# A change to a kernel

A Trainium2 kernel in raw Bass. Each change is traced through the code before it is run; then its result is given, and at the end why.

## The inputs

From the reference program:

~~~python
kernel_name = 'mk_decoder_postln_d1_seqx_r8_070c0b'
~~~

The reference program's inputs, by name, type and shape:

~~~text
x: float32 [4, 256, 128]
ctx_512: float32 [4, 64, 64]
L0_attn_key: float32 [4, 128, 128]
L0_attn_value: float32 [4, 128, 128]
L0_attn_time_maa_x: float32 [128]
L0_attn_time_maa_w: float32 [128]
L0_attn_time_maa_k: float32 [128]
L0_attn_time_maa_v: float32 [128]
L0_attn_time_maa_r: float32 [128]
L0_attn_time_maa_w1: float32 [128, 128]
L0_attn_time_maa_w2: float32 [4, 32, 128]
L0_attn_time_decay: float32 [128]
L0_attn_time_decay_w1: float32 [128, 64]
L0_attn_time_decay_w2: float32 [64, 128]
L0_attn_time_faaaa: float32 [2, 64]
L0_attn_W_r: float32 [128, 128]
L0_attn_W_k: float32 [128, 128]
L0_attn_W_v: float32 [128, 128]
L0_attn_W_o: float32 [128, 128]
L0_attn_ln_w: float32 [128]
L0_attn_ln_b: float32 [128]
L0_xattn_Wk: float32 [128, 128]
L0_xattn_bk: float32 [128]
L0_xattn_Wq: float32 [128, 128]
L0_xattn_bq: float32 [128]
L0_xattn_Wv: float32 [128, 128]
L0_xattn_bv: float32 [128]
L0_xattn_Wck: float32 [64, 128]
L0_xattn_bck: float32 [128]
L0_xattn_Wcq: float32 [128, 128]
L0_xattn_bcq: float32 [128]
L0_xattn_Wcv: float32 [64, 128]
L0_xattn_bcv: float32 [128]
L0_xattn_Wp: float32 [128, 128]
L0_xattn_bp: float32 [128]
L0_ffn_Wqkv: float32 [6, 128, 3072]
L0_ffn_q_scale: float32 [6, 64]
L0_ffn_k_scale: float32 [6, 64]
L0_ffn_Wo: float32 [6, 1024, 128]
L0_ffn_ln_g: float32 [6, 128]
L0_ffn_ln_b: float32 [6, 128]
L0_ffn_W1: float32 [6, 128, 682]
L0_ffn_b1: float32 [6, 682]
L0_ffn_W2: float32 [6, 341, 128]
L0_ffn_b2: float32 [6, 128]
~~~

## The kernel

This version passes the check below. Parts that the changes do not touch are left out, as marked.

~~~python
from contextlib import ExitStack
import concourse.bass as bass
from concourse import mybir
F32 = mybir.dt.float32
BF16 = mybir.dt.bfloat16
I32 = mybir.dt.int32
ALU = mybir.AluOpType
ACT = mybir.ActivationFunctionType
AX_X = mybir.AxisListType.X
P = 128
B, T = 4, 256
N = B * T
TILES = T // P
HALF = 512
# ... lines 15 to 17 left out
XH, XD, CTX, CC = 16, 8, 64, 64
XPAD = 32
HG = 4
DEPTH, LH, LD, WIN = 6, 16, 64, 32
PAIRS = LH // 2
SEG = WIN + P
INNER = 341
FC = [(0, 128), (128, 128), (256, 85)]
QK_SCALE = 8.0
# ... lines 27 to 31 left out
        def sb(name, shape, dt=F32):
            return ctx.enter_context(nc.sbuf_tensor(name, shape, dt))
        def sem(name):
            return ctx.enter_context(nc.semaphore(name))
        psum = ctx.enter_context(nc.psum_tensor("psum", [P, 8 * HALF], F32))
        ps = [psum[:, i * HALF:(i + 1) * HALF] for i in range(8)]
        g = {
            "sb": sb, "sem": sem, "ps": ps, "psum": psum, "t": t, "ctx": ctx,
            "ident": sb("identity", [P, P]), "identb": sb("identity_bf16", [P, P], BF16),
            "ones": sb("channel_mean", [P, P]), "blk": sb("head_mean", [P, P]), "eps": sb("epsilons", [P, 4]),
            "X": sb("X", [P, N]), "Z": sb("Z", [P, N]),
# ... lines 43 to 52 left out
def layer_norm(nc, g, name, src, dst, out=None):
    ps = g["ps"]
    with ExitStack() as scope:
        xc = scope.enter_context(nc.sbuf_tensor(f"{name}_xc", [P, N], F32))
        sq = scope.enter_context(nc.sbuf_tensor(f"{name}_sq", [P, N], F32))
# ... lines 58 to 60 left out
        col = [slice(c * HALF, (c + 1) * HALF) for c in range(2)]
# ... lines 62 to 95 left out
def time_mix(nc, g, scope):
    ps, t, sem = g["ps"], g["t"], g["sem"]
    def sb(name, shape, dt=F32):
        return scope.enter_context(nc.sbuf_tensor(f"tm_{name}", shape, dt))
    x = sb("x", [P, N])
    vec = sb("vec", [P, 9])
# ... lines 102 to 109 left out
    V = sb("V", [P, N])
# ... lines 111 to 116 left out
    S = sb("S", [P, 4 * HALF])
    SX = sb("SX", [P, 2 * HALF])
    Y = sb("Y", [P, N])
# ... lines 120 to 123 left out
    col = [slice(c * HALF, (c + 1) * HALF) for c in range(2)]
# ... lines 125 to 155 left out
    def _(dve):
# ... lines 157 to 185 left out
        for lv in range(1, LEVELS):
# ... lines 187 to 196 left out
            nc.vector.tensor_tensor(halves(suf)[:, :, 0, :], halves(suf)[:, :, 0, :],
                                    wv[:, :, 1:2].broadcast_to([P, n, mm]), ALU.mult).then_inc(s["suf"], 1)
            nc.vector.tensor_tensor(halves(pre)[:, :, 1, :], halves(pre)[:, :, 1, :],
                                    wv[:, :, 0:1].broadcast_to([P, n, mm]), ALU.mult).then_inc(s["pre"], 1)
            nxt = bp[1 + (lv - 1) % 2]
            nc.vector.tensor_tensor(nxt[:, :n].rearrange("p (n o) -> p n o", o=1), wv[:, :, 0:1], wv[:, :, 1:2],
                                    ALU.mult).then_inc(s["bpr"], 1)
# ... lines 204 to 206 left out
            nc.vector.tensor_tensor(rp[lv % 2][:, :, :], R2[:, :, :],
                                    pre[:, :].rearrange("p (o n) -> p o n", o=1).broadcast_to([P, RH, N]),
                                    ALU.mult).then_inc(s["rpr"], 1)
            select(lv - 1, lv - 1)
        select(LEVELS - 1, LEVELS - 1)
        for c in range(2):
            dve.wait_ge(s["yev"], c + 1)
            dve.wait_ge(s["mean"], c + 1)
            nc.vector.tensor_tensor(yc[:, col[c]], Y[:, col[c]], ps[c][:, :], ALU.subtract).then_inc(s["centred"], 1)
        for c in range(2):
            dve.wait_ge(s["centred"], c + 1)
            dve.wait_ge(s["rstd"], c + 1)
            nc.vector.tensor_tensor(yc[:, col[c]], yc[:, col[c]], sq[:, col[c]], ALU.mult).then_inc(s["yn"], 1)
            dve.wait_ge(s["yn"], c + 1)
            nc.vector.tensor_scalar(yc[:, col[c]], yc[:, col[c]], vec[:, 7:8], vec[:, 8:9], ALU.mult, ALU.add).then_inc(s["yna"], 1)
        for c in range(2):
            dve.wait_ge(s["ops"], c + 1)
            nc.vector.tensor_tensor(g["Z"][:, col[c]], x[:, col[c]], ps[4 + c][:, :], ALU.add)
    @block.scalar
    def _(act):
        for c in range(2):
            act.wait_ge(s["m1"], c + 1)
            nc.scalar.activation(m[:, col[c]], ps[c][:, :], ACT.Tanh).then_inc(s["mt"], 1)
        for c in range(2):
            act.wait_ge(s["lps"], c + 1)
            nc.scalar.activation(m[0:64, col[c]], ps[c][0:64, :], ACT.Tanh).then_inc(s["lev"], 1)
        for c in range(2):
            act.wait_ge(s["kps"], c + 1)
            nc.scalar.copy(K[:, col[c]], ps[2 + c][:, :]).then_inc(s["kev"], 1)
        for c in range(2):
            act.wait_ge(s["dps"], c + 1)
            nc.scalar.activation(w[:, col[c]], ps[c][:, :], ACT.Exp, bias=vec[:, 5:6]).then_inc(s["dev"], 1)
            act.wait_ge(s["dev"], c + 1)
            nc.scalar.activation(w[:, col[c]], w[:, col[c]], ACT.Exp, scale=-1.0).then_inc(s["wev"], 1)
        for c in range(2):
            act.wait_ge(s["vps"], c + 1)
            nc.scalar.copy(V[:, col[c]], ps[4 + c][:, :]).then_inc(s["vev"], 1)
        act.wait_ge(s["prep"], 1)
        for c in range(2):
            act.wait_ge(s["rps"], c + 1)
            for h in range(RH):
                r = slice(h * RD, (h + 1) * RD)
                nc.scalar.copy(R2[r, h, col[c]], ps[6 + c][r, :]).then_inc(s["rev"], 1)
        nc.scalar.preload_act_table_set(LN_EXP)
        act.wait_ge(s["gps"], LEVELS + 1)
        for c in range(2):
            nc.scalar.copy(SX[:, col[c]], ps[c][:, :]).then_inc(s["xev"], 1)
        for c in range(2):
            act.wait_ge(s["yps"], c + 1)
            nc.scalar.copy(Y[:, col[c]], ps[4 + c][:, :]).then_inc(s["yev"], 1)
        for c in range(2):
            act.wait_ge(s["centred"], c + 1)
            nc.scalar.activation(sq[:, col[c]], yc[:, col[c]], ACT.Square).then_inc(s["squared"], 1)
        for c in range(2):
            act.wait_ge(s["var"], c + 1)
            nc.scalar.activation(sq[:, col[c]], ps[2 + c][:, :], ACT.Ln, bias=g["eps"][:, 1:2]).then_inc(s["logvar"], 1)
        for c in range(2):
            act.wait_ge(s["logvar"], c + 1)
            nc.scalar.activation(sq[:, col[c]], sq[:, col[c]], ACT.Exp, scale=-0.5).then_inc(s["rstd"], 1)
    @block.tensor
    def _(pe):
        pe.wait_ge(s["in"], 64)
        pe.wait_ge(s["xxx"], 1)
        for c in range(2):
            nc.tensor.matmul(ps[c][:, :], W["w1"], yc[:, col[c]], start=True, stop=True).then_inc(s["m1"], 1)
        for f in range(4):
            for c in range(2):
                pe.wait_ge(s["mt"], c + 1 if f else 2)
                q = slice(32 * f, 32 * f + 32)
                nc.tensor.matmul(ps[2 * f + c][:, :], W["w2"][q, :], m[q, col[c]], start=True, stop=True).then_inc(s["m2"], 1)
        pe.wait_ge(s["addx"], 1)
        for c in range(2):
            nc.tensor.matmul(ps[c][0:64, :], dw1, mixed[:, 0, col[c]], start=True, stop=True).then_inc(s["lps"], 1)
        pe.wait_ge(s["addx"], 2)
        for c in range(2):
            nc.tensor.matmul(ps[2 + c][:, :], W["k"], mixed[:, 1, col[c]], start=True, stop=True).then_inc(s["kps"], 1)
        for c in range(2):
            pe.wait_ge(s["lev"], c + 1)
            nc.tensor.matmul(ps[c][:, :], dw2[:, :], m[0:64, col[c]], start=True, stop=True).then_inc(s["dps"], 1)
        pe.wait_ge(s["addx"], 3)
        for c in range(2):
# ... lines 288 to 290 left out
            o.then_inc(s["vps"], 1)
        pe.wait_ge(s["addx"], 4)
        for c in range(2):
            nc.tensor.matmul(ps[6 + c][:, :], W["r"], mixed[:, 3, col[c]], start=True, stop=True).then_inc(s["rps"], 1)
        def scores(step, kk, rr):
            for bi in range(B * TILES):
                tok = slice(bi * P, (bi + 1) * P)
                o = nc.tensor.matmul(ps[4 * (step % 2) + bi // 2][:, (bi % 2) * 2 * P:(bi % 2 + 1) * 2 * P],
                                     kk[:, tok], rr[:, :, tok], start=True, stop=True)
            o.then_inc(s["gps"], 1)
# ... lines 301 to 304 left out
        pe.wait_ge(s["vev"], 2)
# ... lines 306 to 316 left out
        for b in range(B):
# ... lines 318 to 322 left out
        for c in range(2):
            for b in (2 * c, 2 * c + 1):
                for h in range(RH):
                    r = slice(h * RD, (h + 1) * RD)
                    o0 = (b % 2) * T
                    vt = lambda i: V[:, (b * TILES + i) * P + h * RD:(b * TILES + i) * P + (h + 1) * RD]
                    st = lambda i: S[:, ((b * TILES + i) * RH + h) * P:((b * TILES + i) * RH + h + 1) * P]
                    nc.tensor.matmul(ps[4 + c][r, o0:o0 + P], vt(0), st(0), start=True, stop=True)
                    nc.tensor.matmul(ps[4 + c][r, o0 + P:o0 + T], vt(0), SX[:, (b * RH + h) * P:(b * RH + h + 1) * P], start=True, stop=False)
                    o = nc.tensor.matmul(ps[4 + c][r, o0 + P:o0 + T], vt(1), st(1), start=False, stop=True)
            o.then_inc(s["yps"], 1)
        for c in range(2):
            pe.wait_ge(s["yev"], c + 1)
            nc.tensor.matmul(ps[c][:, :], g["blk"][:, :], Y[:, col[c]], start=True, stop=True).then_inc(s["mean"], 1)
        for c in range(2):
            pe.wait_ge(s["squared"], c + 1)
            nc.tensor.matmul(ps[2 + c][:, :], g["blk"][:, :], sq[:, col[c]], start=True, stop=True).then_inc(s["var"], 1)
        for c in range(2):
            pe.wait_ge(s["yna"], c + 1)
            nc.tensor.matmul(ps[4 + c][:, :], W["o"], yc[:, col[c]], start=True, stop=True).then_inc(s["ops"], 1)
def cross_attention(nc, g, scope):
    ps, t, sem, X, Z = g["ps"], g["t"], g["sem"], g["X"], g["Z"]
    ident, identb = g["ident"], g["identb"]
    GROUPS = XH // HG
    VW = XH * XPAD
    SCALE = XD ** -0.5
    def sb(name, shape, dt=F32):
        return scope.enter_context(nc.sbuf_tensor(f"xa_{name}", shape, dt))
    wts = sb("wts", [P, 3 * P + VW + GROUPS * P])
    cw = sb("cw", [CC, P + VW])
    vec = sb("vec", [P, 5])
# ... lines 354 to 542 stand in the diff
    STEPS = DEPTH * B
    def sb(name, shape, dt=F32):
        return scope.enter_context(nc.sbuf_tensor(f"la_{name}", shape, dt))
    Wqkv = sb("Wqkv", [P, PAIRS, 3 * P])
    Wo = sb("Wo", [P, PAIRS, P])
    W1 = sb("W1", [P, 2 * INNER])
    W2 = sb("W2", [P, len(FC), P])
    vec = sb("vec", [P, 9])
    qks = sb("qks", [P, DEPTH, 2, 2 * LD])
    tc = sb("tc", [P, 2, TILES, 2 * P])
    tab = sb("tab", [P, DEPTH * 2 * HALF])
    mask = sb("mask", [P, TILES, 2 * SEG], BF16)
    xs = sb("xs", [P, T])
    V = sb("V", [P, 4, TILES, P])
    t1, t2, sq, qk = ([sb(f"{n}{i}", [P, HALF]) for i in range(2)] for n in ("t1", "t2", "sq", "qk"))
    ss, rn = ([sb(f"{n}{i}", [P, 8]) for i in range(2)] for n in ("ss", "rn"))
    qT = [sb(f"qT{i}", [P, T]) for i in range(2)]
    kz = [sb(f"kz{i}", [P, 2, T]) for i in range(2)]
    pr = [sb(f"pr{i}", [P, TILES * 2 * SEG]) for i in range(2)]
    mx, sm, rc = ([sb(f"{n}{i}", [P, 4]) for i in range(2)] for n in ("mx", "sm", "rc"))
    PT = [sb(f"PT{i}", [P, 2, T]) for i in range(2)]
    PW = [sb(f"PW{i}", [P, 2, WIN]) for i in range(2)]
    OT = sb("OT", [P, PAIRS, T])
    xf, xc, sqf = sb("xf", [P, T]), sb("xc", [P, T]), sb("sqf", [P, T])
    av, gt = sb("av", [P, len(FC), T]), sb("gt", [P, len(FC), T])
    per_pair = ["proj", "t1", "t2", "ss", "ssg", "sq", "vev", "ln", "rn", "rot", "qk", "tr", "tev", "sc", "max", "nmx", "exp",
                "rc", "pn", "pt", "ptev", "pwev", "pv", "otev"]
    per_step = ["xs", "wo", "x1", "xf", "mean", "xc", "sqf", "var", "lnv", "rstd", "xn", "xng", "hg", "av", "gb", "gelu", "hs", "w2", "x2"]
    s = {n: sem(f"la_{n}") for n in per_pair + per_step + ["in", "tabs", "zero", "x0", "wo_in", "ff_in"]}
    w_in = [sem(f"la_wqkv_in{p}") for p in range(PAIRS)]
    block = scope.enter_context(nc.Block())
    banks = g["psum"][:, 0:TILES * HALF].rearrange("p (t c) -> p t c", t=TILES)
    qk_banks, v_banks = banks[:, :, 0:2 * P], banks[:, :, 2 * P:3 * P]
    sc_banks = g["psum"][:, 3 * HALF:5 * HALF].rearrange("p (t c) -> p t c", t=TILES)[:, :, 0:2 * SEG] \
# ... lines 577 to 580 left out
    def run(eng, slot):
        for p in range(PAIRS):
            slot(0, p, lambda d: p >= d, False)
        with eng.Fori(1, STEPS) as j:
            for p in range(PAIRS):
                slot(j, p, lambda d: True, True)
        for p in range(PAIRS):
            slot(STEPS, p, lambda d: p < d, True)
    @block.sync
    def _(sp):
# ... lines 591 to 593 left out
        def load(layer, pair_wait, wo_wait, x2_wait):
# ... lines 595 to 605 left out
            sp.dma_start(vec[:, :], t["la_vec"][layer]).then_inc(s["ff_in"], 16)
# ... lines 607 to 610 left out
    def _(pe):
        pe.wait_ge(s["in"], 48)
        pe.wait_ge(s["zero"], 4)
        def slot(j, p, live, tail):
            k = PAIRS * j + p
            if live(0):
                if p == 0:
                    pe.wait_ge(s["xs"], 2 * j + 2)
                pe.wait_ge(w_in[p], 16 * (j // B) + 16)
                if live(1):
                    pe.wait_ge(s["t2"], k)
                    pe.wait_ge(s["vev"], k)
# ... lines 623 to 625 left out
            if tail and p == 3:
                pe.wait_ge(s["wo_in"], 16 * ((j - 1) // B) + 16)
# ... lines 628 to 631 left out
            if live(1):
                pe.wait_ge(s["qk"], k)
# ... lines 634 to 645 left out
            if live(3):
                pe.wait_ge(s["pn"], k - 2)
# ... lines 648 to 651 left out
                for h in range(2):
                    for i in range(TILES):
                        c0 = (2 * i + h) * SEG + WIN
# ... lines 655 to 657 left out
                o.then_inc(s["pt"], 1)
            if live(1):
                pe.wait_ge(s["tev"], 3 * k)
                if live(2):
                    pe.wait_ge(s["exp"], k - 1)
                qq, kk = qT[(p + 1) % 2], kz[(p + 1) % 2]
# ... lines 664 to 666 left out
                nc.tensor.matmul(seg(ps[4][:, 0:2 * SEG]), qq[:, P:T], kk[:, :, P - WIN:T], start=False, stop=True, skip_group_check=True).then_inc(s["sc"], 1)
            if tail and p == 7:
                pe.wait_ge(s["hs"], j)
# ... lines 670 to 672 left out
            if live(3):
# ... lines 674 to 676 left out
                for h in range(2):
                    r = slice(h * LD, (h + 1) * LD)
                    pt = PT[(p + 1) % 2]
# ... lines 680 to 682 left out
                o.then_inc(s["pv"], 1)
# ... lines 684 to 690 left out
        def hidden(j, c):
            f0, n = FC[c]
            if c == 0:
                pe.wait_ge(s["ff_in"], 48 * ((j - 1) // B) + 48)
# ... lines 695 to 701 left out
    def _(dve):
        nc.vector.tensor_copy(X[:, :], X0[:, :]).then_inc(s["x0"], 1)
        nc.vector.memset(kz[0][:, :, :], 0.0).then_inc(s["zero"], 1)
        nc.vector.memset(kz[1][:, :, :], 0.0).then_inc(s["zero"], 1)
        nc.vector.memset(PW[0][:, :, :], 0.0).then_inc(s["zero"], 1)
        nc.vector.memset(PW[1][:, :, :], 0.0).then_inc(s["zero"], 1)
        nc.vector.memset(gt[:, :, :], 0.0).then_inc(s["zero"], 1)
# ... lines 709 to 726 left out
        def slot(j, p, live, tail):
# ... lines 728 to 730 left out
            if tail and p == 4:
                dve.wait_ge(s["mean"], j)
                nc.vector.tensor_tensor(xc[:, :], xf[:, :], ps[6][:, 0:T], ALU.subtract).then_inc(s["xc"], 1)
# ... lines 734 to 737 left out
            if live(0):
                dve.wait_ge(s["proj"], k + 1)
                if live(2):
                    dve.wait_ge(s["qk"], k - 1)
                tiles = lambda x: x.rearrange("p (t c) -> p t c", t=TILES)
                nc.vector.tensor_tensor(tiles(t1[a][:, :]), qk_banks, tiles(tab[:, bass.ds(j // B * 2 * HALF, HALF)]), ALU.mult).then_inc(s["t1"], 1)
                nc.vector.tensor_tensor(tiles(t2[a][:, :]), qk_banks, tiles(tab[:, bass.ds(j // B * 2 * HALF + HALF, HALF)]), ALU.mult).then_inc(s["t2"], 1)
            if live(0) and p == PAIRS - 1:
                shift_in(xs, X, ((j + 1) % B) * T, s["xs"])
            if live(2):
                dve.wait_ge(s["exp"], k - 1)
                nc.vector.reciprocal(rc[a][:, :], sm[a][:, :]).then_inc(s["rc"], 1)
            if tail and p == 3:
                dve.wait_ge(s["wo"], j)
                nc.vector.tensor_tensor(X[:, bass.ds(off, T)], X[:, bass.ds(off, T)], ps[6][:, 0:T], ALU.add).then_inc(s["x1"], 1)
                dve.wait_ge(s["x1"], j)
                shift_in(xf, X, off, s["xf"])
            if live(3):
                dve.wait_ge(s["pt"], k - 2)
                if live(5):
                    dve.wait_ge(s["pv"], k - 4)
                nc.vector.tensor_copy(PT[(p + 1) % 2][:, :, :].rearrange("p h t -> p (h t)"), ps[5][:, :]).then_inc(s["ptev"], 1)
            if tail and p == 4:
                dve.wait_ge(s["rstd"], j)
                nc.vector.tensor_tensor(xc[:, :], xc[:, :], sqf[:, :], ALU.mult).then_inc(s["xn"], 1)
                dve.wait_ge(s["xn"], j)
                dve.wait_ge(s["ff_in"], 48 * ((j - 1) // B) + 48)
                nc.vector.tensor_scalar(xc[:, :], xc[:, :], vec[:, 7:8], vec[:, 8:9], ALU.mult, ALU.add).then_inc(s["xng"], 1)
            if tail and p == 5:
                values(j, 1)
            if live(0):
                dve.wait_ge(s["sq"], k + 1)
                nc.vector.tensor_reduce(ss[a][:, :], heads(sq[a][:, :]), AX_X, ALU.add).then_inc(s["ss"], 1)
                dve.wait_ge(s["ss"], k + 1)
                nc.vector.tensor_scalar(ss[a][:, :], ss[a][:, :], 1e-24, None, ALU.max).then_inc(s["ssg"], 1)
            if live(1):
                b = (p + 1) % 2
                dve.wait_ge(s["sc"], k)
                nc.vector.tensor_reduce(mx[b][:, :].rearrange("p (t h) -> p t h", t=TILES), sc_banks, AX_X, ALU.max).then_inc(s["max"], 1)
                dve.wait_ge(s["max"], k)
                nc.vector.tensor_scalar(mx[b][:, :], mx[b][:, :], -QK_SCALE, None, ALU.mult).then_inc(s["nmx"], 1)
            if tail and p == 7:
                dve.wait_ge(s["w2"], j)
                nc.vector.scalar_tensor_tensor(X[:, bass.ds(off, T)], ps[6][:, 0:T], vec[:, 6:7], X[:, bass.ds(off, T)],
                                               ALU.add, ALU.add).then_inc(s["x2"], 1)
        def values(j, c):
            n = FC[c][1]
            dve.wait_ge(s["hg"], 3 * (j - 1) + c + 1)
            nc.vector.tensor_scalar(av[0:n, c, :], ps[6][0:n, 0:T], vec[0:n, c:c + 1], None, ALU.add).then_inc(s["av"], 1)
# ... lines 787 to 790 left out
    def _(pool):
        def slot(j, p, live, tail):
            k = PAIRS * j + p
            a = p % 2
            if live(2):
                pool.wait_ge(s["rc"], k - 1)
                nc.gpsimd.tensor_tensor(seg(pr[a][:, :]), seg(pr[a][:, :]), bc(rc[a][:, :], SEG), ALU.mult).then_inc(s["pn"], 1)
            if tail and p == 7:
                pool.wait_ge(s["gelu"], j)
                pool.wait_ge(s["av"], 3 * j)
                nc.gpsimd.tensor_tensor(av[:, :, :], av[:, :, :], gt[:, :, :], ALU.mult).then_inc(s["hs"], 1)
            if live(0):
                pool.wait_ge(s["t2"], k + 1)
                half = lambda x: x[:, :].rearrange("p (h u d) -> p h u d", u=2, d=LD // 2)
                nc.gpsimd.tensor_tensor(half(t1[a]), half(t1[a]), half(t2[a])[:, :, ::-1, :], ALU.add).then_inc(s["rot"], 1)
                pool.wait_ge(s["rot"], k + 1)
                pool.wait_ge(s["rn"], k + 1)
                if live(2):
                    pool.wait_ge(s["tr"], k - 1)
                nc.gpsimd.tensor_tensor(heads(qk[a][:, :]), heads(t1[a][:, :]), bc(rn[a][:, :], LD), ALU.mult).then_inc(s["qk"], 1)
        run(pool, slot)
    @block.scalar
    def _(act):
        act.wait_ge(s["zero"], 6)
        def slot(j, p, live, tail):
            k = PAIRS * j + p
            a = p % 2
            if live(2):
                act.wait_ge(s["nmx"], k - 1)
                if live(4):
                    act.wait_ge(s["pt"], k - 3)
                for i in range(TILES):
                    for h in range(2):
                        n = 2 * i + h
                        o = nc.scalar.activation(pr[a][:, n * SEG:(n + 1) * SEG], ps[3 + i][:, h * SEG:(h + 1) * SEG], ACT.Exp,
                                                 scale=QK_SCALE, bias=mx[a][:, n:n + 1], accum_out=sm[a][:, n:n + 1])
                o.then_inc(s["exp"], 1)
# ... lines 828 to 834 left out
            if live(1):
# ... lines 836 to 839 left out
                nc.scalar.copy(qT[b][:, :], ps[2][:, 0:T]).then_inc(s["tev"], 1)
                for h in range(2):
                    r = slice(h * LD, (h + 1) * LD)
                    nc.scalar.copy(kz[b][r, h, :], ps[2][r, T:]).then_inc(s["tev"], 1)
            if tail and p == 4:
                act.wait_ge(s["var"], j)
                nc.scalar.activation(sqf[:, :], ps[6][:, 0:T], ACT.Ln, bias=eps[:, 0:1]).then_inc(s["lnv"], 1)
                act.wait_ge(s["lnv"], j)
                nc.scalar.activation(sqf[:, :], sqf[:, :], ACT.Exp, scale=-0.5).then_inc(s["rstd"], 1)
            if live(0):
# ... lines 850 to 852 left out
                nc.scalar.activation(sq[a][:, :].rearrange("p (t c) -> p t c", t=TILES), qk_banks, ACT.Square).then_inc(s["sq"], 1)
                if live(4):
                    act.wait_ge(s["pv"], k - 3)
                nc.scalar.copy(V[:, p % 4, :, :], v_banks).then_inc(s["vev"], 1)
            if live(3):
                act.wait_ge(s["pt"], k - 2)
                if live(5):
                    act.wait_ge(s["pv"], k - 4)
                nc.scalar.copy(PW[(p + 1) % 2][96:P, :, :], ps[7][96:P, T:].rearrange("p (h q) -> p h q", h=2)[:, :, 0:WIN]).then_inc(s["pwev"], 1)
            if tail and p == 5:
                gates(j, 1)
            if live(0):
                act.wait_ge(s["ssg"], k + 1)
                nc.scalar.activation(rn[a][:, :], ss[a][:, :], ACT.Ln, scale=SS_SCALE).then_inc(s["ln"], 1)
                act.wait_ge(s["ln"], k + 1)
                nc.scalar.activation(rn[a][:, :], rn[a][:, :], ACT.Exp, scale=-0.5, bias=eps[:, 2:3]).then_inc(s["rn"], 1)
            if tail and p == 6:
                act.wait_ge(s["gb"], 3 * j)
                nc.scalar.activation(gt[:, :, :], gt[:, :, :], ACT.Gelu).then_inc(s["gelu"], 1)
                nc.scalar.preload_act_table_set(LN_EXP)
            if live(3):
                act.wait_ge(s["pv"], k - 2)
                if tail and p == 3:
                    act.wait_ge(s["wo"], j)
                nc.scalar.copy(OT[:, (p - 3) % PAIRS, :], ps[7][:, 0:T]).then_inc(s["otev"], 1)
        def gates(j, c):
            n = FC[c][1]
            act.wait_ge(s["av"], 3 * (j - 1) + c + 1)
            nc.scalar.activation(gt[0:n, c, :], ps[6][0:n, T:2 * T], ACT.Identity, bias=vec[0:n, 3 + c:4 + c]).then_inc(s["gb"], 1)
        run(act, slot)
def _constants():
    import numpy as np
    bf16 = lambda a: (np.ascontiguousarray(a, np.float32).view(np.uint32) >> 16).astype(np.uint16)
    i = np.arange(P)
    c = {"ident": np.eye(P, dtype=np.float32), "identb": bf16(np.eye(P)),
         "ones": np.full((P, P), 1.0 / P, np.float32),
         "blk": np.where(i[:, None] // RD == i[None, :] // RD, 1.0 / RD, 0.0).astype(np.float32)}
    eps = np.zeros((P, 4), np.float32)
    eps[:, 0], eps[:, 1], eps[:, 2] = LN_EPS, GN_EPS, 0.5 * np.log(SS_SCALE)
    c["eps"] = eps
    m = np.zeros((P, LEVELS, P), np.int32)
    src, tgt = i[:, None], i[None, :]
    m[:, 0] = src == tgt
    for lv in range(LEVELS - 1):
        h = 1 << lv
        m[:, lv + 1] = (src // (2 * h) == tgt // (2 * h)) & (src % (2 * h) < h) & (tgt % (2 * h) >= h)
# ... lines 899 to 908 stand in the diff
    for tile in range(TILES):
        mask[:, tile] = np.where(near & (k + tile * P >= 0), 0.0, -BIG)[:, None, :]
    c["la_mask"] = bf16(mask.reshape(P, TILES, 2 * SEG))
    half = np.arange(0, LD, 2, dtype=np.float64)
    pos = np.arange(T, dtype=np.float64)
    freqs = (pos[:, None] * (1.0 / 10000.0 ** (half / LD))[None, :])
    scale = ((half + 0.4 * LD) / (1.4 * LD))[None, :] ** ((pos - T // 2) / (WIN // 2))[:, None]
    tc = np.zeros((2, T, 2, 2, 2, LD // 2))
    for n, sc in enumerate((scale, 1.0 / scale)):
        tc[0, :, n] = (np.cos(freqs) * sc)[:, None, None, :]
        tc[1, :, n, :, 0] = (np.sin(freqs) * sc)[:, None, :]
        tc[1, :, n, :, 1] = -(np.sin(freqs) * sc)[:, None, :]
    c["la_tc"] = tc.reshape(2, TILES, P, 2 * P).transpose(2, 0, 1, 3).astype(np.float32)
    return c
def _layout(a):
    import numpy as np
    f = lambda n: np.asarray(a[n])
    cols = lambda *names: np.stack([f(n).reshape(P) for n in names], 1)
    d = {"xT": f("x").reshape(N, P).T}
    tm = "L0_attn_"
    d["tm_vec"] = cols(*(tm + n for n in ("time_maa_x", "time_maa_w", "time_maa_k", "time_maa_v", "time_maa_r", "time_decay",
                                          "time_faaaa", "ln_w", "ln_b")))
    d["tm_w"] = np.concatenate([f(tm + "time_maa_w1"), f(tm + "time_maa_w2").reshape(P, P), f(tm + "W_r"), f(tm + "W_k"),
                                f(tm + "W_v"), f(tm + "W_o"), f(tm + "time_decay_w1")], 1)
    d["tm_dw2"] = f(tm + "time_decay_w2")
    xa = "L0_xattn_"
    def padded(w):
        out = np.zeros((w.shape[0], XH, XPAD), np.float32)
        out[:, :, :XD] = w.reshape(-1, XH, XD)
        return out.reshape(-1, XH * XPAD)
    wp = padded(f(xa + "Wp").T).T.reshape(XH // HG, P, P).transpose(1, 0, 2).reshape(P, -1)
    d["xa_w"] = np.concatenate([f(xa + "Wq"), f(xa + "Wk"), f(xa + "Wcq"), padded(f(xa + "Wv")), wp], 1)
    d["xa_cw"] = np.concatenate([f(xa + "Wck"), padded(f(xa + "Wcv"))], 1)
    d["xa_vec"] = cols(*(xa + n for n in ("bq", "bk", "bcq", "bck", "bp")))
    d["xa_vb"] = np.broadcast_to(np.stack([padded(f(xa + n)[None])[0] for n in ("bv", "bcv")]), (P, 2, XH * XPAD))
# ... lines 944 to 952 left out
    vec = np.zeros((DEPTH, 9, P), np.float32)
# ... lines 954 to 958 left out
    qk = np.stack([f(la + "q_scale"), f(la + "k_scale")], 1)
# ... lines 960 to 974 left out
~~~

## The check

Each version is built for the chip and then run in the instruction-level simulator with its race detector on. The run must end, and the outputs must be finite and agree with the reference within bounds. A version can fail by a data race, a semaphore race, a deadlock, NaN or inf, wrong values, a read of memory that it has not written, or a refusal by the build. The simulator fills memory that was never written with NaN and refuses most reads of bytes that still belong to an earlier tile.

## Change 1, to the kernel above

~~~diff
--- before.py
+++ after.py
@@ -354,189 +354,259 @@
     vb = sb("vb", [P, 2, VW])
     ctxT = sb("ctxT", [CC, B * P])
     hm = sb("hm", [P, XH])
-    causal = sb("causal", [P, 2, 2 * T], BF16)
+    causal = sb("causal", [P, HG * P], BF16)
     xb = sb("xb", [P, T])
     cb = sb("cb", [CC, P])
-    qT, kT, qcT, kcT = (sb(n, [P, T]) for n in ("qT", "kT", "qcT", "kcT"))
-    kz = sb("kz", [P, XH, T])
-    kcz = sb("kcz", [P, XH, CTX])
-    V = sb("V", [P, TILES, VW])
-    Vc = sb("Vc", [P, XH // 2, 2 * XPAD])
-    Pb = [sb(f"Pb{i}", [P, 4 * HALF]) for i in range(2)]
+    qT, kT, qcT = (sb(n, [P, T]) for n in ("qT", "kT", "qcT"))
+    kcT = sb("kcT", [P, B * CTX])
+    kz = [sb(f"kz{i}", [P, HG, T]) for i in range(2)]
+    kcz = [sb(f"kcz{i}", [P, HG, CTX]) for i in range(2)]
+    V = sb("V", [P, GROUPS, TILES, P])
+    Vc = sb("Vc", [P, GROUPS, 2, 2 * XPAD])
+    Pb = [sb(f"Pb{i}", [P, 4 * HALF]) for i in range(GROUPS)]
     PT = [sb(f"PT{i}", [P, 2 * HALF]) for i in range(2)]
-    mx, sm, rc = (sb(n, [P, 2, 16]) for n in ("mx", "sm", "rc"))
+    mx, sm, rc = (sb(n, [P, GROUPS, 16]) for n in ("mx", "sm", "rc"))
     Y = sb("Y", [P, GROUPS, T])
     Wq, Wk, Wcq = (wts[:, i * P:(i + 1) * P] for i in range(3))
     Wv = wts[:, 3 * P:3 * P + VW]
     Wp = wts[:, 3 * P + VW:].rearrange("p (g c) -> p g c", g=GROUPS)
-    def parts(a):
-        return [(a[:, 0:2 * HALF].rearrange("p (h k) -> p h k", k=T), 0, 4, T),
-                (a[:, 2 * HALF:3 * HALF].rearrange("p (h k) -> p h k", k=P), 4, 8, P),
-                (a[:, 3 * HALF:4 * HALF].rearrange("p (h k) -> p h k", k=CTX), 8, 16, CTX)]
-    def psum_parts():
-        r = lambda b, k: ps[b][:, :].rearrange("p (h k) -> p h k", k=k)
-        return [(r(0, T), 0, 2, T), (r(1, T), 2, 4, T), (r(2, P), 4, 8, P), (r(3, CTX), 8, 16, CTX)]
-    def sbuf_parts(a):
-        r = lambda b, k: a[:, b * HALF:(b + 1) * HALF].rearrange("p (h k) -> p h k", k=k)
-        return [r(0, T), r(1, T), r(2, P), r(3, CTX)]
-    col = lambda a, i, lo, hi, n: a[:, i, lo:hi].rearrange("p (h o) -> p h o", o=1).broadcast_to([P, hi - lo, n])
-    names = ["in", "zero", "xb", "qps", "kps", "qcps", "kcps", "vps", "vcps", "qev", "kev", "qcev", "kcev", "kz", "kcz", "vev", "vcev",
-             "sps", "max", "sub", "exp", "sum", "rc", "pn", "tps", "pev", "yps", "yev", "wps", "res"]
+    BANKS = [(0, 2, T), (2, 4, T), (4, 8, P), (8, 16, CTX)]
+    rows = lambda a, n: a.rearrange("p (h k) -> p h k", k=n)
+    bank_of = lambda a, i: a[:, i * HALF:(i + 1) * HALF]
+    names = ["in", "zero", "xb", "qps", "qcps", "kcps", "kev", "qev", "qcev", "kcev", "kz", "vps", "vev",
+             "sps", "max", "nmx", "exp", "rc", "pn", "tps", "pev", "pv", "yev", "wps", "res"]
     s = {n: sem(f"xa_{n}") for n in names}
     block = scope.enter_context(nc.Block())
+    def run(slot):
+        def over(eng):
+            for u in range(GROUPS):
+                slot(0, u, lambda d: u >= d, False)
+            with eng.Fori(1, B) as b:
+                for u in range(GROUPS):
+                    slot(b, u, lambda d: True, True)
+            for u in range(3):
+                slot(B, u, lambda d: u < d, True)
+        return over
     @block.sync
     def _(sp):
         for dst, src in ((wts[:, :], "xa_w"), (cw[:, :], "xa_cw"), (vec[:, :], "xa_vec"), (vb[:, :, :], "xa_vb"),
-                         (ctxT[:, :], "ctxT"), (hm[:, :], "xa_hm"), (causal[:, :, :], "xa_causal")):
+                         (ctxT[:, :], "ctxT"), (hm[:, :], "xa_hm"), (causal[:, :], "xa_causal")):
             sp.dma_start(dst, t[src]).then_inc(s["in"], 16)
     NIN = 7 * 16
     @block.tensor
     def _(pe):
         pe.wait_ge(s["in"], NIN)
-        def scores(b, u):
-            hs = slice(HG * u, HG * u + HG)
-            if u:
-                pe.wait_ge(s["sub"], GROUPS * b + u)
-            for i in range(2):
-                nc.tensor.matmul(ps[i][:, :], identb[:, :], causal[:, 1, :], start=True, stop=False)
-                nc.tensor.matmul(ps[i][:, :], qT[:, P:T], kz[:, HG * u + 2 * i:HG * u + 2 * i + 2, :], start=False, stop=True)
-            nc.tensor.matmul(ps[2][:, :], identb[:, :], causal[:, 0, :], start=True, stop=False)
-            nc.tensor.matmul(ps[2][:, :], qT[:, 0:P], kz[:, hs, 0:P], start=False, stop=True)
-            for i in range(TILES):
-                o = nc.tensor.matmul(ps[3][:, i * T:(i + 1) * T], qcT[:, i * P:(i + 1) * P], kcz[:, hs, :], start=True, stop=True)
-            o.then_inc(s["sps"], 1)
-        with pe.Fori(0, B) as b:
-            pe.wait_ge(s["xb"], 2 * b + 2)
-            nc.tensor.matmul(ps[1][:, 0:T], Wk, xb[:, :], start=True, stop=True).then_inc(s["kps"], 1)
-            nc.tensor.matmul(ps[0][:, 0:T], Wq, xb[:, :], start=True, stop=True).then_inc(s["qps"], 1)
-            nc.tensor.matmul(ps[3][:, 0:CTX], cw[:, 0:P], cb[:, 0:CTX], start=True, stop=True).then_inc(s["kcps"], 1)
-            nc.tensor.matmul(ps[2][:, 0:T], Wcq, xb[:, :], start=True, stop=True).then_inc(s["qcps"], 1)
-            for i in range(TILES):
-                nc.tensor.matmul(ps[4 + i][:, :], xb[:, i * P:(i + 1) * P], Wv, start=True, stop=True).then_inc(s["vps"], 1)
-            nc.tensor.matmul(ps[6][:, :], cb[:, :], cw[:, P:], start=True, stop=True).then_inc(s["vcps"], 1)
-            pe.wait_ge(s["kz"], 16 * b + 16)
-            pe.wait_ge(s["kcz"], b + 1)
-            pe.wait_ge(s["qev"], b + 1)
-            pe.wait_ge(s["qcev"], b + 1)
-            scores(b, 0)
-            for u in range(GROUPS):
-                if u + 1 < GROUPS:
-                    scores(b, u + 1)
-                p = Pb[u % 2]
-                pe.wait_ge(s["pn"], 3 * GROUPS * b + 3 * (u + 1))
-                for i in range(2):
-                    if u or i:
-                        pe.wait_ge(s["pev"], 2 * (2 * GROUPS * b + 2 * u + i))
-                    else:
-                        pe.wait_ge(s["vev"], 2 * b + 2)
-                    for h in range(2):
-                        hh = 2 * i + h
-                        q1 = hh * T
-                        q0 = 2 * HALF + hh * P
-                        nc.tensor.transpose(ps[4][:, h * T:h * T + P], p[:, q0:q0 + P], ident[:, :])
-                        nc.tensor.transpose(ps[4][:, h * T + P:(h + 1) * T], p[:, q1:q1 + P], ident[:, :])
-                        nc.tensor.transpose(ps[5][:, h * P:(h + 1) * P], p[:, q1 + P:q1 + T], ident[:, :])
-                    for q in range(TILES):
-                        c0 = 3 * HALF + q * T + i * P
-                        o = nc.tensor.transpose(ps[5][:, T + q * P:T + (q + 1) * P], p[:, c0:c0 + P], ident[:, :])
-                    o.then_inc(s["tps"], 1)
-                    pe.wait_ge(s["pev"], 2 * (2 * GROUPS * b + 2 * u + i + 1))
-                    if i == 0:
-                        if u:
-                            pe.wait_ge(s["yev"], GROUPS * b + u)
-                        else:
-                            pe.wait_ge(s["vcev"], 2 * b + 2)
-                    pt = PT[i]
-                    for h in range(2):
-                        hh = 2 * i + h
-                        v = slice((HG * u + hh) * XPAD, (HG * u + hh + 1) * XPAD)
-                        r = slice(XPAD * hh, XPAD * hh + XPAD)
-                        nc.tensor.matmul(ps[6][r, 0:T], V[:, 0, v], pt[:, h * T:(h + 1) * T], start=True, stop=False, skip_group_check=True)
-                        nc.tensor.matmul(ps[6][r, P:T], V[:, 1, v], pt[:, HALF + h * P:HALF + (h + 1) * P], start=False, stop=False, skip_group_check=True)
-                    o = nc.tensor.matmul(ps[6][64 * i:64 * i + 64, 0:T], Vc[:, 2 * u + i, :], pt[:, HALF + T:], start=False, stop=True, skip_group_check=True)
-                o.then_inc(s["yps"], 1)
-            pe.wait_ge(s["yev"], GROUPS * b + GROUPS)
-            for u in range(GROUPS):
-                o = nc.tensor.matmul(ps[7][:, 0:T], Wp[:, u, :], Y[:, u, :], start=(u == 0), stop=(u == GROUPS - 1))
-            o.then_inc(s["wps"], 1)
+        nc.tensor.matmul(ps[6][:, 0:B * CTX], cw[:, 0:P], ctxT[:, :].rearrange("c (b r k) -> c b r k", b=B, r=2)[:, :, 0, :],
+                         start=True, stop=True).then_inc(s["kcps"], 1)
+        pe.wait_ge(s["kcev"], 1)
+        def slot(b, u, live, tail):
+            g = GROUPS * b + u
+            qk = lambda i: scores(g, u, i, live)
+            if live(0) and u == 0:
+                if live(1):
+                    pe.wait_ge(s["vev"], 3 * g)
+                nc.tensor.matmul(ps[7][:, 0:T], Wk, X[:, bass.ds(b * T, T)], start=True, stop=True)
+                nc.tensor.matmul(ps[7][:, T:2 * T], Wq, X[:, bass.ds(b * T, T)], start=True, stop=True).then_inc(s["qps"], 1)
+            if live(2) and u == 0:
+                turned(g, u, 0)
+            if live(0):
+                if u == 0:
+                    pe.wait_ge(s["qev"], b + 1)
+                pe.wait_ge(s["kz"], g + 1)
+                qk(0)
+            if live(2) and u != 0:
+                turned(g, u, 0)
+            if live(0):
+                qk(1)
+                qk(2)
+                if u == 0:
+                    if live(3):
+                        pe.wait_ge(s["yev"], g - 2)
+                    nc.tensor.matmul(ps[6][:, 0:T], Wcq, X[:, bass.ds(b * T, T)], start=True, stop=True).then_inc(s["qcps"], 1)
+            if live(2):
+                turned(g, u, 1)
+            if live(0) and u == 0:
+                pe.wait_ge(s["qcev"], b + 1)
+            if live(2):
+                weighted(g, u, 0, live)
+            if live(0):
+                qk(3)
+                if u == 0:
+                    pe.wait_ge(s["xb"], 2 * b + 2)
+                else:
+                    pe.wait_ge(s["vev"], 3 * g)
+                    if tail and u == 3:
+                        pe.wait_ge(s["res"], b)
+                c = slice(u * P, (u + 1) * P)
+                for i in range(TILES):
+                    nc.tensor.matmul(ps[7][:, i * P:(i + 1) * P], xb[:, i * P:(i + 1) * P], Wv[:, c], start=True, stop=True)
+                nc.tensor.matmul(ps[7][:, 2 * P:3 * P], cb[:, :], cw[:, P + u * P:2 * P + u * P], start=True, stop=True).then_inc(s["vps"], 1)
+            if live(2):
+                weighted(g, u, 1, live)
+            if tail and u == 2:
+                pe.wait_ge(s["yev"], GROUPS * b)
+                pe.wait_ge(s["vev"], (3 * g + 3) if live(0) else 3 * GROUPS * B)
+                for n in range(GROUPS):
+                    o = nc.tensor.matmul(ps[7][:, 0:T], Wp[:, n, :], Y[:, n, :], start=(n == 0), stop=(n == GROUPS - 1))
+                o.then_inc(s["wps"], 1)
+        def scores(g, u, i, live):
+            if live(1):
+                pe.wait_ge(s["exp"], 4 * (g - 1) + i + 1)
+            kk, kc = kz[u % 2], kcz[u % 2]
+            if i < 2:
+                nc.tensor.matmul(ps[i][:, :], qT[:, P:T], kk[:, 2 * i:2 * i + 2, :], start=True, stop=False, skip_group_check=True)
+                nc.tensor.matmul(rows(ps[i][:, :], T)[:, :, P:T], identb[:, :], causal[:, 0:2 * P], start=False, stop=True,
+                                 skip_group_check=True).then_inc(s["sps"], 1)
+            elif i == 2:
+                nc.tensor.matmul(ps[2][:, :], qT[:, 0:P], kk[:, :, 0:P], start=True, stop=False)
+                nc.tensor.matmul(ps[2][:, :], identb[:, :], causal[:, :], start=False, stop=True).then_inc(s["sps"], 1)
+            else:
+                for q in range(TILES):
+                    o = nc.tensor.matmul(ps[3][:, q * T:(q + 1) * T], qcT[:, q * P:(q + 1) * P], kc[:, :, :], start=True, stop=True)
+                o.then_inc(s["sps"], 1)
+        def turned(g, u, i):
+            p = Pb[(u - 2) % GROUPS]
+            n = g - 2
+            pe.wait_ge(s["pn"], 4 * n + 4)
+            if i:
+                pe.wait_ge(s["pev"], 2 * (2 * n + 1))
+            for h in range(2):
+                hh = 2 * i + h
+                q1 = hh * T
+                q0 = 2 * HALF + hh * P
+                nc.tensor.transpose(ps[4][:, h * T:h * T + P], p[:, q0:q0 + P], ident[:, :])
+                nc.tensor.transpose(ps[4][:, h * T + P:(h + 1) * T], p[:, q1:q1 + P], ident[:, :])
+                nc.tensor.transpose(ps[5][:, h * P:(h + 1) * P], p[:, q1 + P:q1 + T], ident[:, :])
+            for q in range(TILES):
+                c0 = 3 * HALF + q * T + i * P
+                o = nc.tensor.transpose(ps[5][:, T + q * P:T + (q + 1) * P], p[:, c0:c0 + P], ident[:, :])
+            o.then_inc(s["tps"], 1)
+        def weighted(g, u, i, live):
+            n = g - 2
+            un = (u - 2) % GROUPS
+            pe.wait_ge(s["pev"], 2 * (2 * n + i + 1))
+            if i == 0:
+                pe.wait_ge(s["vev"], 3 * n + 3)
+                if live(3):
+                    pe.wait_ge(s["yev"], n)
+            pt = PT[i]
+            for h in range(2):
+                hh = 2 * i + h
+                v = slice(hh * XPAD, (hh + 1) * XPAD)
+                nc.tensor.matmul(ps[6][v, 0:T], V[:, un, 0, v], pt[:, h * T:(h + 1) * T], start=True, stop=False, skip_group_check=True)
+                nc.tensor.matmul(ps[6][v, P:T], V[:, un, 1, v], pt[:, HALF + h * P:HALF + (h + 1) * P], start=False, stop=False, skip_group_check=True)
+            nc.tensor.matmul(ps[6][64 * i:64 * i + 64, 0:T], Vc[:, un, i, :], pt[:, HALF + T:], start=False, stop=True,
+                             skip_group_check=True).then_inc(s["pv"], 1)
+        run(slot)(pe)
     @block.vector
     def _(dve):
-        nc.vector.memset(Vc[:, :, :], 0.0).then_inc(s["zero"], 1)
+        nc.vector.memset(Vc[:, :, :, :], 0.0).then_inc(s["zero"], 1)
         dve.wait_ge(s["in"], NIN)
         dve.wait_ge(s["zero"], 1)
-        with dve.Fori(0, B) as b:
-            nc.vector.tensor_copy(xb[:, :], X[:, bass.ds(b * T, T)]).then_inc(s["xb"], 1)
-            nc.vector.tensor_copy(cb[:, :], ctxT[:, bass.ds(b * P, P)]).then_inc(s["xb"], 1)
-            dve.wait_ge(s["kev"], b + 1)
-            for h in range(XH):
-                nc.vector.tensor_scalar(kz[:, h, :], kT[:, :], hm[:, h:h + 1], None, ALU.mult).then_inc(s["kz"], 1)
-            dve.wait_ge(s["kcev"], b + 1)
-            nc.vector.tensor_tensor(kcz[:, :, :], kcT[:, 0:CTX].rearrange("p (o k) -> p o k", o=1).broadcast_to([P, XH, CTX]),
-                                    hm[:, :].rearrange("p (h o) -> p h o", o=1).broadcast_to([P, XH, CTX]), ALU.mult).then_inc(s["kcz"], 1)
-            for i in range(TILES):
-                dve.wait_ge(s["vps"], 2 * b + i + 1)
-                nc.vector.tensor_tensor(V[:, i, :], ps[4 + i][:, :], vb[:, 0, :], ALU.add).then_inc(s["vev"], 1)
-            dve.wait_ge(s["vcps"], b + 1)
-            for h in range(2):
-                r = slice(64 * h, 64 * h + 64)
-                pair = lambda a: a.rearrange("p (n h d) -> p n h d", h=2, d=XPAD)[:, :, h, :]
-                nc.vector.tensor_tensor(Vc[r, :, h * XPAD:(h + 1) * XPAD], pair(ps[6][r, :]), pair(vb[r, 1, :]), ALU.add).then_inc(s["vcev"], 1)
-            def shifted(u):
-                dve.wait_ge(s["sps"], GROUPS * b + u + 1)
-                for a, lo, hi, n in psum_parts():
-                    nc.vector.tensor_reduce(mx[:, u % 2, lo:hi], a, AX_X, ALU.max).then_inc(s["max"], 1)
-                dve.wait_ge(s["max"], 4 * GROUPS * b + 4 * (u + 1))
-                if u >= 2:
-                    dve.wait_ge(s["tps"], 2 * GROUPS * b + 2 * (u - 1))
-                for (a, lo, hi, n), d in zip(psum_parts(), sbuf_parts(Pb[u % 2])):
-                    i = nc.vector.tensor_tensor(d, a, col(mx, u % 2, lo, hi, n), ALU.subtract)
-                i.then_inc(s["sub"], 1)
-            shifted(0)
-            for u in range(GROUPS):
+        dve.wait_ge(s["kcev"], 1)
+        def slot(b, u, live, tail):
+            g = GROUPS * b + u
+            if live(0) and u == 0:
+                nc.vector.tensor_scalar(xb[:, :], X[:, bass.ds(b * T, T)], 1.0, None, ALU.mult).then_inc(s["xb"], 1)
+                nc.vector.tensor_scalar(cb[:, :], ctxT[:, bass.ds(b * P, P)], 1.0, None, ALU.mult).then_inc(s["xb"], 1)
+                dve.wait_ge(s["kev"], b + 1)
+                keys(b, g, 0)
+            if live(0):
+                maxima(g, u, 0)
+            if live(1):
+                dve.wait_ge(s["exp"], 4 * g)
+                nc.vector.reciprocal(rc[:, (u - 1) % GROUPS, :], sm[:, (u - 1) % GROUPS, :]).then_inc(s["rc"], 1)
+            if live(2):
+                turned(g, 0, live)
+            if live(0):
+                maxima(g, u, 1)
+                maxima(g, u, 2)
+            if live(2):
+                turned(g, 1, live)
+            if live(0):
                 if u + 1 < GROUPS:
-                    shifted(u + 1)
-                dve.wait_ge(s["exp"], GROUPS * b + u + 1)
-                for a, lo, hi, n in parts(Pb[u % 2]):
-                    nc.vector.tensor_reduce(sm[:, u % 2, lo:hi], a, AX_X, ALU.add).then_inc(s["sum"], 1)
-                dve.wait_ge(s["sum"], 3 * GROUPS * b + 3 * (u + 1))
-                nc.vector.reciprocal(rc[:, u % 2, :], sm[:, u % 2, :]).then_inc(s["rc"], 1)
-            dve.wait_ge(s["wps"], b + 1)
-            nc.vector.scalar_tensor_tensor(Z[:, bass.ds(b * T, T)], ps[7][:, 0:T], vec[:, 4:5], X[:, bass.ds(b * T, T)],
-                                           ALU.add, ALU.add).then_inc(s["res"], 1)
+                    keys(b, g + 1, u + 1)
+                maxima(g, u, 3)
+                dve.wait_ge(s["vps"], g + 1)
+                c = slice(u * P, (u + 1) * P)
+                nc.vector.tensor_tensor(V[:, u, :, :], ps[7][:, 0:2 * P].rearrange("p (t c) -> p t c", t=TILES),
+                                        vb[:, 0:1, c].broadcast_to([P, TILES, P]), ALU.add).then_inc(s["vev"], 1)
+                for h in range(2):
+                    r = slice(64 * h, 64 * h + 64)
+                    pair = lambda a: a.rearrange("p (n h d) -> p n h d", h=2, d=XPAD)[:, :, h, :]
+                    nc.vector.tensor_tensor(Vc[r, u, :, h * XPAD:(h + 1) * XPAD], pair(ps[7][r, 2 * P:3 * P]), pair(vb[r, 1, c]),
+                                            ALU.add).then_inc(s["vev"], 1)
+            if tail and u == 2:
+                o = (b - 1) * T
+                dve.wait_ge(s["wps"], b)
+                nc.vector.scalar_tensor_tensor(Z[:, bass.ds(o, T)], ps[7][:, 0:T], vec[:, 4:5], X[:, bass.ds(o, T)],
+                                               ALU.add, ALU.add).then_inc(s["res"], 1)
+        def keys(b, g, u):
+            for h in range(HG):
+                nc.vector.tensor_scalar(kz[u % 2][:, h, :], kT[:, :], hm[:, HG * u + h:HG * u + h + 1], None, ALU.mult)
+            nc.vector.tensor_tensor(kcz[u % 2][:, :, :], kcT[:, bass.ds(b * CTX, CTX)].rearrange("p (o k) -> p o k", o=1).broadcast_to([P, HG, CTX]),
+                                    hm[:, HG * u:HG * u + HG].rearrange("p (h o) -> p h o", o=1).broadcast_to([P, HG, CTX]),
+                                    ALU.mult).then_inc(s["kz"], 1)
+        def maxima(g, u, i):
+            lo, hi, n = BANKS[i]
+            dve.wait_ge(s["sps"], 4 * g + i + 1)
+            nc.vector.tensor_reduce(mx[:, u, lo:hi], rows(ps[i][:, :], n), AX_X, ALU.max).then_inc(s["max"], 1)
+            dve.wait_ge(s["max"], 4 * g + i + 1)
+            nc.vector.tensor_scalar(mx[:, u, lo:hi], mx[:, u, lo:hi], -SCALE, None, ALU.mult).then_inc(s["nmx"], 1)
+        def turned(g, i, live):
+            n = g - 2
+            dve.wait_ge(s["tps"], 2 * n + i + 1)
+            if live(3):
+                dve.wait_ge(s["pv"], 2 * (n - 1) + i + 1)
+            for c in range(2):
+                nc.vector.tensor_copy(PT[i][:, c * HALF:(c + 1) * HALF], ps[4 + c][:, :]).then_inc(s["pev"], 1)
+        run(slot)(dve)
     @block.gpsimd
     def _(pool):
-        with pool.Fori(0, B) as b:
-            for u in range(GROUPS):
-                pool.wait_ge(s["rc"], GROUPS * b + u + 1)
-                for a, lo, hi, n in parts(Pb[u % 2]):
-                    nc.gpsimd.tensor_tensor(a, a, col(rc, u % 2, lo, hi, n), ALU.mult).then_inc(s["pn"], 1)
+        def slot(b, u, live, tail):
+            if live(1):
+                g = GROUPS * b + u
+                un = (u - 1) % GROUPS
+                pool.wait_ge(s["rc"], g)
+                for i, (lo, hi, n) in enumerate(BANKS):
+                    a = rows(bank_of(Pb[un], i), n)
+                    r = rc[:, un, lo:hi].rearrange("p (h o) -> p h o", o=1).broadcast_to([P, hi - lo, n])
+                    nc.gpsimd.tensor_tensor(a, a, r, ALU.mult).then_inc(s["pn"], 1)
+        run(slot)(pool)
     @block.scalar
     def _(act):
         act.wait_ge(s["in"], NIN)
-        with act.Fori(0, B) as b:
-            act.wait_ge(s["kps"], b + 1)
-            nc.scalar.activation(kT[:, :], ps[1][:, 0:T], ACT.Identity, bias=vec[:, 1:2]).then_inc(s["kev"], 1)
-            act.wait_ge(s["kcps"], b + 1)
-            nc.scalar.activation(kcT[:, 0:CTX], ps[3][:, 0:CTX], ACT.Identity, bias=vec[:, 3:4]).then_inc(s["kcev"], 1)
-            act.wait_ge(s["qps"], b + 1)
-            nc.scalar.activation(qT[:, :], ps[0][:, 0:T], ACT.Identity, bias=vec[:, 0:1]).then_inc(s["qev"], 1)
-            act.wait_ge(s["qcps"], b + 1)
-            nc.scalar.activation(qcT[:, :], ps[2][:, 0:T], ACT.Identity, bias=vec[:, 2:3]).then_inc(s["qcev"], 1)
-            def exps(u):
-                act.wait_ge(s["sub"], GROUPS * b + u + 1)
-                nc.scalar.activation(Pb[u % 2][:, :], Pb[u % 2][:, :], ACT.Exp, scale=SCALE).then_inc(s["exp"], 1)
-            exps(0)
-            for u in range(GROUPS):
-                if u + 1 < GROUPS:
-                    exps(u + 1)
-                for i in range(2):
-                    act.wait_ge(s["tps"], 2 * GROUPS * b + 2 * u + i + 1)
-                    if u:
-                        act.wait_ge(s["yps"], GROUPS * b + u)
-                    for c in range(2):
-                        nc.scalar.copy(PT[i][:, c * HALF:(c + 1) * HALF], ps[4 + c][:, :]).then_inc(s["pev"], 1)
-                act.wait_ge(s["yps"], GROUPS * b + u + 1)
-                nc.scalar.copy(Y[:, u, :], ps[6][:, 0:T]).then_inc(s["yev"], 1)
+        act.wait_ge(s["kcps"], 1)
+        nc.scalar.activation(kcT[:, :], ps[6][:, 0:B * CTX], ACT.Identity, bias=vec[:, 3:4]).then_inc(s["kcev"], 1)
+        def slot(b, u, live, tail):
+            g = GROUPS * b + u
+            if live(0) and u == 0:
+                act.wait_ge(s["qps"], b + 1)
+                nc.scalar.activation(kT[:, :], ps[7][:, 0:T], ACT.Identity, bias=vec[:, 1:2]).then_inc(s["kev"], 1)
+                nc.scalar.activation(qT[:, :], ps[7][:, T:2 * T], ACT.Identity, bias=vec[:, 0:1]).then_inc(s["qev"], 1)
+            if live(3):
+                act.wait_ge(s["pv"], 2 * (g - 2))
+                if tail and u == 3:
+                    act.wait_ge(s["wps"], b)
+                nc.scalar.copy(Y[:, (u - 3) % GROUPS, :], ps[6][:, 0:T]).then_inc(s["yev"], 1)
+            if live(0):
+                if tail:
+                    act.wait_ge(s["tps"], 2 * (g - 3))
+                exps(g, u, 0)
+                exps(g, u, 1)
+                if u == 0:
+                    act.wait_ge(s["qcps"], b + 1)
+                    nc.scalar.activation(qcT[:, :], ps[6][:, 0:T], ACT.Identity, bias=vec[:, 2:3]).then_inc(s["qcev"], 1)
+                exps(g, u, 2)
+                exps(g, u, 3)
+        def exps(g, u, i):
+            lo, hi, n = BANKS[i]
+            act.wait_ge(s["nmx"], 4 * g + i + 1)
+            for r in range(hi - lo):
+                o = nc.scalar.activation(Pb[u][:, i * HALF + r * n:i * HALF + (r + 1) * n], ps[i][:, r * n:(r + 1) * n], ACT.Exp,
+                                         scale=SCALE, bias=mx[:, u, lo + r:lo + r + 1], accum_out=sm[:, u, lo + r:lo + r + 1])
+            o.then_inc(s["exp"], 1)
+        run(slot)(act)
 def local_layers(nc, g, scope):
     ps, t, sem, X, X0 = g["ps"], g["t"], g["sem"], g["Z"], g["X"]
     ident, identb, eps = g["ident"], g["identb"], g["eps"]
@@ -899,10 +969,7 @@
     c["tm_masks"] = m
     c["xa_hm"] = (i[:, None] // XD == np.arange(XH)[None, :]).astype(np.float32)
     cut = np.where(i[None, :] > i[:, None], -BIG, 0.0)
-    causal = np.zeros((P, 2, 2 * T))
-    causal[:, 0] = np.tile(cut, (1, 4))
-    causal[:, 1] = np.tile(np.concatenate([np.zeros((P, P)), cut], 1), (1, 2))
-    c["xa_causal"] = bf16(causal)
+    c["xa_causal"] = bf16(np.tile(cut, (1, HG)))
     q, k = i[:, None], np.arange(SEG)[None, :] - WIN
     near = (k <= q) & (q - k <= WIN)
     mask = np.zeros((P, TILES, 2, SEG))
~~~

### Trace

1. Hunks in order.
- Allocations: `causal` [P,512] bf16, `kcT` [P,256], `kz`/`kcz` two slots of HG heads, `V` and `Vc` indexed by group, four `Pb`, `mx/sm/rc` [P,4,16].
- `run`: prologue b=0 with `live(d) = u>=d`, `Fori(1,B)` fully live, epilogue b=4, u=0..2, `live(d) = u<d`; g = 4b+u.
- PE: projections in ps[7] and ps[6], `scores` in ps[0..3], `turned` in ps[4], ps[5], `weighted` in ps[6], Wp in ps[7].
- DVE: `keys`, `maxima`, reciprocal, PT copies, V/Vc, Z.
- Pool: four multiplies per group on `pn`.
- ACT: kT, qT, qcT, Y, Exp from PSUM with `accum_out=sm`.
- Constant `xa_causal` = tile(cut, 4), [P,512].

2. Space. `Pb` grows 16 KiB, `kz` shrinks from 16 to 8 KiB, `kcz` from 4 to 2 KiB. Net growth is about 6 KiB; no total is formed.

3. Counts per group: sps 4, max 4, nmx 4, exp 4, pn 4, tps 2, pev 4, pv 2, vev 3, yev 1, kz 1, rc 1. Last trips: yev fires at g=3..15 and 16,17,18, which is 16; the last Wp waits `yev >= GROUPS*b` = 16 and vev 48. `turned` runs g=2..17 (n=0..15). The totals meet.

4. Deadlock? PE g=0: Wk/Wq (qps 1), ACT kev/qev, DVE `keys(0,0,0)` gives kz 1, scores, Wcq, qcev, qk(3), vps 1. DVE's order (max0, max1, max2, keys(1), max3, vps) matches PE's. At g=2, PE `turned(g,u,0)` needs pn 4, from rc 1, from DVE g=1 after `exp >= 4`; all earlier. At g=4, ACT waits `tps >= 2*(g-3)` = 2, met at g=2; PE's `yev >= g-2` = 2 comes from ACT's Y copy in slot 4, which needs pv 4 from g=3. No cycle appears.

5. ps[7]. At g=4 Wk/Wq wait `vev >= 3*g` = 12, all V reads of groups 0..3. The V projection at u==0 follows PE's `qev` wait, and qT is the later of ACT's two reads. At g=6, Wp waits vev 21. At g=7 the projection waits `res >= b`. At g=8 Wk follows vev 24, issued on DVE after the Z read. Epilogue Wp: vev 48. Closed by those waits.

6. ps[6]. kcps is read by ACT; PE waits `kcev`. Wcq at g=4 waits yev 2, the Y copy of group 1. `weighted(g,u,0)` at g=4 follows `qcev >= b+1` and `yev >= n` = 2. ACT's Y copy at g waits `pv >= 2*(g-2)`, both halves of group g-3. Ordered. Y rewrite: the copy of group 4 (slot 0) at g=7 waits `wps >= b`; later slots follow in ACT's FIFO.

7. ps[0..3]. `scores` waits `exp >= 4*(g-1)+i+1`; ACT's exp waited `nmx`, which follows DVE's reduce through `max`. DVE and ACT never share a bank at once. Accumulation: the first matmul has start=True over the whole bank and sets all columns, and the mask matmul adds on columns P:T. The Trainium skill page "PSUM — Partial Sum Buffer" states that a matmul without the first flag adds where the bit is set. The strided [128,2,128] output against a flat 256-column operand has equal counts; whether the builder accepts it is not visible.

8. ps[4], ps[5]. `turned(g,u,1)` waits `pev >= 2*(2n+1)`. `turned(g,u,0)` has no pev wait, but PE's previous `weighted(g-1,.,1)` waited `pev >= 2*(2(n-1)+2)` = 4n, every copy of group n-1. PT[i] rewrite waits `pv >= 2(n-1)+i+1`. Closed.

9. kz rewrite. `keys(b,g+1,u+1)` writes slot (u+1)%2, last read by group g-1's scores; DVE already waited `sps >= 4(g-1)+4`. `keys(b,g,0)` at g=4 rewrites slot 0 read by group 2. The four `tensor_scalar` writes carry no increment; `kz` rides on the later `tensor_tensor`. The PSUM page gives VectorE a strict FIFO queue, and the passing `shifted` used a last-instruction increment; accepted with some residual doubt about completion.

10. kT, qT, qcT rewrite at g=4. ACT waits `qps`; PE's qps follows vev 12, issued on DVE after `keys(0,3,3)`, and follows PE's own earlier reads of qT in matmul order. qcT follows `qcps`, after qk(3) of g=3. xb/cb: DVE waited `vps >= 4` in slot 3. V slot u at g: last read by `weighted` of g-4 in slot g-2, before vps g+1.

11. Pb, sm, rc, mx. Exp into Pb[u] at g waits `tps >= 2*(g-3)`, both transposes of group g-4, which follow pn. sm slot u: reciprocal of group g-4 precedes `rc`, `pn`, `tps`, so it is ordered. rc slot at g (group g-1): Pool read it for g-5; DVE waited tps of group g-3 in slot g-1, after later pn. mx slot u: ACT read for g-4; sps 4g+i+1 follows exp of g-1. All 16 sm columns are written before `exp >= 4*g`.

12. Semaphore races. `xb` wait 2b+2 counts both DVE increments. `pev` waits are even, at pair ends. `pn`: the passing wait was a multiple of 3, now of 4, whole groups. The next group's pn cannot start before... test: Pool group n+1 needs rc n+2, which can arrive before PE waits 4n+4, but increments come from one queue. Same pattern as other single-engine counters. In the prologue `wait_ge(s["yev"], n)` is guarded by live(3), so no zero waits: g=3 gives 1; `tps` at g=4 gives 2.

13. Same-engine read after write. DVE `maxima` waits `max`. Z at g=6 writes new columns; X is only read. The xb copy became `tensor_scalar` on a `bass.ds` view, legal. PE now reads `X[:, bass.ds(b*T,T)]` as a moving operand with a register offset; no printed PE line uses one, and the Trainium skill does not say whether the builder allows it. In `Fori`, `o=(b-1)*T` is a register expression like others. DVE `tensor_tensor` inputs at r=64.. have one SBUF input only.

14. Values. kcT takes columns 0:64 of each batch's 128, as `cb[:, 0:CTX]` did. Vc[r,u,n,h] takes head 2n+h of group u; zeros off-diagonal from the memset. ps[3] column q*T+i*P selects heads 2i,2i+1. Mask for ps[0/1] covers keys P:T for queries P:T, matching the old `causal[:,1]`. exp(SCALE*x − SCALE*max) matches. `accum_out` is used the same way in local_layers' printed Exp, one call per row.

15. Weighing. No certain fault was found. The riskiest access is `turned(g,u,0)` overwriting ps[4], ps[5] with no own pev wait, closed by the `pev` wait in the previous `weighted(.,1)`. Remaining risks: the register-offset matmul operand or strided output refused at build, or an unincremented kz write flagged as a race. The forecast is a pass.

Verdict before the run: it passes the check (chance of passing: 66 in 100).

### Result

The version passed the check.

## Why change 1 passed

A near version failed with a data race:

~~~text
PsumBankConflict: PSUM bank conflict (core 0): Activation READ(psum) and the earlier PE WRITE(psum) both use PSUM bank 7, partitions 0-31, and nothing orders them: the earlier instruction is PE instruction #131 and engine Activation is only synchronized with PE instructions through #130.
Prior Instruction I-570 :  PE Matmult out=[dt.float32@psum_set+3840:[[4096, 128], [1, 256]]] in=[dt.float32@X_set:[[1024, 128], [1, 256]], dt.float32@xa_wts_set:[[1408, 128], [1, 128]]] start_tensor_calc=True stop_tensor_calc=True tile_size=(128, 128) tile_position=(0, 0)  update:S[xa_qps]++1
[cut]
~~~

From that version to this one:

~~~diff
--- before.py
+++ after.py
@@ -374,5 +374,5 @@
     rows = lambda a, n: a.rearrange("p (h k) -> p h k", k=n)
     bank_of = lambda a, i: a[:, i * HALF:(i + 1) * HALF]
-    names = ["in", "zero", "xb", "kps", "qps", "qcps", "kcps", "kev", "qev", "qcev", "kcev", "kz", "vps", "vev",
+    names = ["in", "zero", "xb", "qps", "qcps", "kcps", "kev", "qev", "qcev", "kcev", "kz", "vps", "vev",
              "sps", "max", "nmx", "exp", "rc", "pn", "tps", "pev", "pv", "yev", "wps", "res"]
     s = {n: sem(f"xa_{n}") for n in names}
@@ -406,5 +406,5 @@
                 if live(1):
                     pe.wait_ge(s["vev"], 3 * g)
-                nc.tensor.matmul(ps[7][:, 0:T], Wk, X[:, bass.ds(b * T, T)], start=True, stop=True).then_inc(s["kps"], 1)
+                nc.tensor.matmul(ps[7][:, 0:T], Wk, X[:, bass.ds(b * T, T)], start=True, stop=True)
                 nc.tensor.matmul(ps[7][:, T:2 * T], Wq, X[:, bass.ds(b * T, T)], start=True, stop=True).then_inc(s["qps"], 1)
             if live(2) and u == 0:
@@ -582,7 +582,6 @@
             g = GROUPS * b + u
             if live(0) and u == 0:
-                act.wait_ge(s["kps"], b + 1)
+                act.wait_ge(s["qps"], b + 1)
                 nc.scalar.activation(kT[:, :], ps[7][:, 0:T], ACT.Identity, bias=vec[:, 1:2]).then_inc(s["kev"], 1)
-                act.wait_ge(s["qps"], b + 1)
                 nc.scalar.activation(qT[:, :], ps[7][:, T:2 * T], ACT.Identity, bias=vec[:, 0:1]).then_inc(s["qev"], 1)
             if live(3):
~~~

The easiest break is PSUM bank 7 at `u == 0`. The change puts the `Wk` result in `ps[7][:, 0:T]` and the `Wq` result in `ps[7][:, T:2 * T]`. Before the change they stood in `ps[1]` and `ps[0]`, so a wait on `kps` alone was enough.

The Trainium skill page "PSUM — Partial Sum Buffer" gives the rule: two engines on one bank × quadrant collide even at disjoint columns. It also states that matmuls complete in program order. The message agrees with the first point.

The line that holds is `act.wait_ge(s["qps"], b + 1)` ahead of the `kT` read. `qps` rides on the `Wq` matmul, the later of the two, so both writes have finished before ScalarE touches the bank.

The near version waited only on `kps` there. Its message names I-570 with `update:S[xa_qps]++1` and output `psum_set+3840`, which is 7·512 + 256, the `Wq` half. Activation was synchronized through #130 and the write was #131. The reader is cut from the message; it is likely the `kT` activation on `ps[7][:, 0:T]`. By the skill page such an overlap raises a collision error on the chip (not run).

The trace in hindsight. The forecast was right, but it named `turned(g,u,0)` as the riskiest access and never tested the `kT` read against the `Wq` write in bank 7. Step 5 skips that pair; step 10 cites the `qps` wait only for buffer reuse. Steps 5 to 11 decided it, and their counts recount correctly.

Step 2 is off: "about 6 KiB" omits `causal` (−1 KiB) and `mx/sm/rc` (+384 B); the net is 5504 bytes. Step 9 leaned partly on the passing `shifted`.

The pass settles, for build and simulator only, the `bass.ds` matmul operand, the strided mask output and the unincremented `kz` writes.

To carry over. When a change packs two matmul outputs into one PSUM bank × quadrant, and the later matmul does not itself wait until the read of the earlier part is done, check that the first ScalarE or VectorE read of either part is ordered after the last matmul into that bank (for example by a wait on its increment or on a later matmul's), not only after the one that wrote its columns.
